# Graph neural network layers with edge sorting and segmented edge sums

A Trainium2 kernel in raw Bass, and a series of changes to it. Each change is traced through the code, then its result is given.

The kernel loads the edge list, counts and places edges per node with one-hot matmuls into PSUM, and sorts edges by scattering them to computed rows. Each layer then gathers table rows per sorted edge with indirect DMAs, scans them on Vector into running sums, stores those sums to DRAM and reads one row per node back. `update_nodes` multiplies the sums by weights on the tensor engine in chunks of seven node columns, while Scalar evacuates transposes and takes square roots and Vector adds, clamps and normalises. Many buffers are double or quadruple slots, and explicit semaphore counts order every engine and DMA; `run_rounds` emits a first round, a hardware loop and a last round. `Link` makes Vector wait for its own previous instruction where a result is read back.

## The inputs

The reference program's inputs, by name, type and shape:

~~~text
x: float32 [12500, 64]
src: int32 [200000]
dst: int32 [200000]
L0_gnn_W1: float32 [128, 128]
L0_gnn_b1: float32 [128]
L0_gnn_W2: float32 [128, 64]
L0_gnn_b2: float32 [64]
L1_gnn_W1_root: float32 [64, 64]
L1_gnn_W1_rel: float32 [64, 64]
L1_gnn_b1: float32 [64]
L1_gnn_W2_root: float32 [64, 64]
L1_gnn_W2_rel: float32 [64, 64]
L1_gnn_b2: float32 [64]
L2_gnn_W_src: float32 [64, 64]
L2_gnn_b_src: float32 [64]
L2_gnn_W_dst: float32 [64, 64]
L2_gnn_b_dst: float32 [64]
L3_gnn_W1: float32 [64, 64]
L3_gnn_W2: float32 [64, 64]
L3_gnn_W3: float32 [64, 64]
L3_gnn_W4: float32 [64, 1]
~~~

## The kernel

This version passes the check below. Parts that the changes do not touch are left out, as marked.

~~~python
import concourse.bass as bass
from concourse import mybir
from contextlib import ExitStack
F32 = mybir.dt.float32
BF16 = mybir.dt.bfloat16
I32 = mybir.dt.int32
ALU = mybir.AluOpType
ACT = mybir.ActivationFunctionType
AX = mybir.AxisListType
P = 128
N = 12500
D = 64
H = 128
E = 200000
GROUP = 17
BUFS = 4
AHEAD = BUFS - 1
EDGE_COLS = 1564
ROUNDS = EDGE_COLS // (BUFS * GROUP)
EDGES = P * EDGE_COLS
LAST_EDGES = E - (P - 1) * EDGE_COLS
NODE_COLS = (N + P - 1) // P
NODES = P * NODE_COLS
LAST_NODES = N - (NODE_COLS - 1) * P
NO_NODE = P * P - 1
CHUNK = 7
CHUNK_PAIRS = NODE_COLS // (2 * CHUNK)
DIGIT_BITS = 7
TILES = EDGES // P
BLOCKS = (TILES + P - 1) // P
LAST_TILES = TILES - (BLOCKS - 1) * P
LOW_AT, HIGH_AT, TURN_AT = 3, 8, 12
EPS = 1e-5
assert EDGE_COLS == BUFS * GROUP * ROUNDS and EDGES >= E and 0 < LAST_EDGES <= EDGE_COLS
assert NODE_COLS == 2 * CHUNK * CHUNK_PAIRS
class Link:
    def __init__(self, eng, sem):
        self.eng, self.sem, self.before, self.n = eng, sem, 0, 0
    def __call__(self, ins):
        self.n += 1
        ins.then_inc(self.sem, 1)
        self.eng.wait_ge(self.sem, self.before + self.n)
    def start_loop(self):
        self.done, self.n = self.before + self.n, 0
    def iteration(self, i, steps):
        self.before, self.n = self.done + i * steps, 0
    def end_loop(self, rounds, steps):
        assert self.n == steps, (self.n, steps)
        self.before, self.n = self.done + rounds * steps, 0
class Scope:
    def __init__(self, nc, ctx, prefix):
        self.nc, self.ctx, self.prefix, self.sems = nc, ctx, prefix, []
    def sb(self, name, shape, dtype):
        return self.ctx.enter_context(self.nc.sbuf_tensor(self.prefix + name, shape, dtype))
    def ps(self, name, shape, dtype):
        return self.ctx.enter_context(self.nc.psum_tensor(self.prefix + name, shape, dtype))
    def sem(self, name):
        if not self.sems:
            self.ctx.callback(self.clear)
        self.sems.append(self.nc.alloc_semaphore(self.prefix + name))
        return self.sems[-1]
    def clear(self):
        self.nc.clear_and_free_semaphores(self.sems)
        self.nc.all_engine_barrier()
def part_wait(eng):
    eng.nop(nofuse=True)
def wait_if(eng, sem, value):
    if not (isinstance(value, int) and value <= 0):
        eng.wait_ge(sem, value)
def run_rounds(eng, rounds, body):
    body(0)
    with eng.Fori(1, rounds - 1) as i:
        body(i)
    body(rounds - 1)
# ... lines 75 to 131 left out
        def _(pool):
            pool.iota(row_i[:, :], pattern=[[1, P]], base=0, channel_multiplier=0).then_inc(iota_done, 1)
            pool.iota(part_i[:, :], pattern=[[0, 1]], base=0, channel_multiplier=1).then_inc(iota_done, 1)
            pool.iota(pos_i[:, :], pattern=[[0, 1]], base=0, channel_multiplier=EDGE_COLS).then_inc(iota_done, 1)
# ... lines 136 to 150 left out
def load_edges(nc, cst, name, raw, keys, others, key_rows):
    with ExitStack() as ctx:
# ... lines 153 to 173 left out
        @block.scalar
        def _(act):
            load(act, 1, others)
        @block.gpsimd
        def _(pool):
            for k in range(2):
                pool.memset(tiles_i[k][:, BLOCKS - 1, :], NO_NODE).then_inc(padded, 1)
        @block.sync
        def _(sp):
            load(sp, 0, keys)
            sp.wait_ge(converted, 2)
            sp.dma_start(key_rows[0:(BLOCKS - 1) * P * P].rearrange("(b g p) -> g b p", b=BLOCKS - 1, p=P),
                         tiles_f[0][:, 0:BLOCKS - 1, :]).then_inc(rows_stored, 16)
            sp.dma_start(key_rows[(BLOCKS - 1) * P * P:EDGES].rearrange("(g p) -> g p", p=P),
                         tiles_f[0][0:LAST_TILES, BLOCKS - 1, :]).then_inc(rows_stored, 16)
            sp.wait_ge(rows_stored, 32)
        @block.tensor
        def _(pe):
            for k in range(2):
                pe.wait_ge(converted, 2)
                if k == 1:
                    pe.wait_ge(read_done, 1)
                for b in range(BLOCKS):
                    g = P if b < BLOCKS - 1 else LAST_TILES
                    last = nc.tensor.transpose(turned[:, b, 0:g], tiles_f[k][0:g, b, :], cst.ident[0:g, 0:g])
                last.then_inc(turned_done, 1)
# ... lines 200 to 209 left out
                    nc.vector.tensor_copy(raw.key_col[:, :], flat)
                nc.vector.tensor_copy(col_i[:, :], flat).then_inc(read_done, 1)
                dve.wait_ge(read_done, k + 1)
                if k == 0:
                    nc.vector.tensor_copy(raw.payload[:, :, 0], col_i[:, :])
                for digit, op, by in ((raw.low[k], ALU.bitwise_and, P - 1),
                                      (raw.high[k], ALU.logical_shift_right, DIGIT_BITS)):
                    link(nc.vector.tensor_scalar(digit_i[:, :], col_i[:, :], by, None, op))
                    link(nc.vector.tensor_copy(digit[:, :], digit_i[:, :]))
            link(nc.vector.scalar_tensor_tensor(out=table_row[:, :], in0=raw.low[1][:, :], scalar=float(NODE_COLS),
                                                in1=raw.high[1][:, :], op0=ALU.mult, op1=ALU.add))
            link(nc.vector.tensor_scalar(raw.payload[:, :, 1], table_row[:, :], float(NODES - 1), None, ALU.min))
def one_hot(nc, cst, out, digit, width):
    shape = [P, GROUP, width]
    return nc.vector.tensor_tensor(out, cst.row_b[:, 0:width].unsqueeze(1).to_broadcast(shape),
                             digit.unsqueeze(2).to_broadcast(shape), ALU.is_equal)
def count_edges(nc, cst, low, high, o):
    with ExitStack() as ctx:
        s = Scope(nc, ctx, "cnt_")
        one_low = s.sb("one_low", [P, 2, GROUP, P], BF16)
        one_high = s.sb("one_high", [P, 2, GROUP, NODE_COLS], BF16)
        zero_b = s.sb("zero_b", [P, P], BF16)
        counted = s.ps("counted", [P, NODE_COLS], F32)
        hot_ready, hot_free, zeroed, sums_done = s.sem("hot_ready"), s.sem("hot_free"), s.sem("zeroed"), s.sem("sums")
        block = ctx.enter_context(nc.Block())
        rounds = TILES // (2 * GROUP)
        @block.vector
        def _(dve):
            nc.vector.memset(zero_b[:, :], 0.0).then_inc(zeroed, 1)
            def round_(i):
                for b in range(2):
                    wait_if(dve, hot_free, i * 2 + b - 1)
                    at = bass.ds((i * 2 + b) * GROUP, GROUP)
                    one_hot(nc, cst, one_low[:, b, :, :], low[:, at], P)
                    one_hot(nc, cst, one_high[:, b, :, :], high[:, at], NODE_COLS).then_inc(hot_ready, 1)
            run_rounds(dve, rounds, round_)
            dve.wait_ge(sums_done, 1)
            nc.vector.tensor_copy(o.count[:, :], counted[:, :])
        @block.tensor
        def _(pe):
            pe.wait_ge(zeroed, 1)
            nc.tensor.matmul(counted[:, :], zero_b[:, :], zero_b[:, 0:NODE_COLS], start=True, stop=False)
            def round_(i):
                for b in range(2):
                    pe.wait_ge(hot_ready, i * 2 + b + 1)
                    for u in range(GROUP):
                        last = nc.tensor.matmul(counted[:, :], one_low[:, b, u, :], one_high[:, b, u, :],
                                                start=False, stop=False)
                    last.then_inc(hot_free, 1)
            run_rounds(pe, rounds, round_)
            nc.tensor.matmul(counted[:, :], zero_b[:, :], zero_b[:, 0:NODE_COLS], start=False, stop=True).then_inc(sums_done, 1)
def place_nodes(nc, cst, name, o):
    with ExitStack() as ctx:
        s = Scope(nc, ctx, name)
        total = s.sb("total", [P, NODE_COLS], F32)
        col_end = s.sb("col_end", [P, NODE_COLS], F32)
        has = s.sb("has", [P, NODE_COLS], F32)
        work = s.sb("work", [P, NODE_COLS], F32)
# ... lines 268 to 273 left out
        def _(pe):
            nc.tensor.matmul(within[:, :], cst.up_to[:, :], o.count[:, :], start=True, stop=True)
            nc.tensor.matmul(totals[:, :], cst.ones[:, :], o.count[:, :], start=True, stop=True).then_inc(prefix_done, 1)
        @block.scalar
        def _(act):
            act.wait_ge(degree_ready, 1)
            nc.scalar.activation(root[:, :], o.inv_root[:, :], ACT.Sqrt).then_inc(root_done, 1)
        @block.vector
        def _(dve):
            link = Link(dve, link_sem)
            nc.vector.tensor_scalar(o.inv_root[:, :], o.count[:, :], 1.0, None, ALU.max).then_inc(degree_ready, 1)
            link(nc.vector.tensor_scalar(has[:, :], o.count[:, :], 0.0, None, ALU.is_gt))
            dve.wait_ge(prefix_done, 1)
# ... lines 287 to 301 left out
def sort_edges(nc, cst, name, raw, nodes, key_rows, sorted_edges, fills=(), states=()):
    with ExitStack() as ctx:
# ... lines 304 to 331 left out
        def _(sp):
            flat = key_rows.rearrange("(a e) -> a e", a=1)
            sp.wait_ge(zeroed, 1)
            def round_(i):
                for b in range(2):
                    wait_if(sp, keys_free, i * 2 + b - 1)
                    piece = flat[:, bass.ds((i * 2 + b) * (GROUP * P), GROUP * P)]
                    sp.dma_start(keys[:, b, :, :].rearrange("p g e -> p (g e)"),
                                 piece.to_broadcast([P, GROUP * P])).then_inc(keys_in[b], 16)
                    for fill in fills:
                        view = fill[0:EDGES, :].rearrange("(p t) f -> p (t f)", p=P)
                        sp.dma_start(view[:, bass.ds((i * 2 + b) * (GROUP * H), GROUP * H)],
                                     zeros[:, :]).then_inc(filled, 16)
            run_rounds(sp, rounds, round_)
            for state, width in states:
                sp.dma_start(state[EDGES:EDGES + P, :], zeros[:, 0:width]).then_inc(filled, 16)
            wait_if(sp, filled, 16 * (len(fills) * rounds * 2 + len(states)))
        @block.gpsimd
        def _(pool):
            pool.memset(zeros[:, :], 0.0).then_inc(zeroed, 1)
            pool.iota(place_i[:, :], pattern=[[P, TILES]], base=0, channel_multiplier=0).then_inc(iota_done, 1)
            def round_(i):
                for b in range(2):
                    pool.wait_ge(target_ready, i * 2 + b + 1)
                    part_wait(pool)
                    for u in range(GROUP):
                        pool.indirect_dma_start(out=sorted_edges[:, :], out_offset=rows(target[:, b, u:u + 1]),
                                                in_=payload[:, b, u, :], in_offset=None).then_inc(scattered[b], 16)
            run_rounds(pool, rounds, round_)
            for b in range(2):
                pool.wait_ge(scattered[b], 16 * GROUP * rounds)
        @block.vector
        def _(dve):
# ... lines 365 to 371 left out
            def hot_high(group, b):
                one_hot(nc, cst, one_high[:, b, :, :], raw.high[0][:, bass.ds(group * GROUP, GROUP)],
                        NODE_COLS).then_inc(hot_ready, 1)
            hot_low(0, 0)
            hot_high(0, 0)
            dve.wait_ge(hot_ready, 1)
            link.start_loop()
            steps = 2
# ... lines 380 to 418 left out
            def round_(i):
                for b in range(2):
                    group = i * 2 + b
                    for u in range(GROUP):
                        v = b * GROUP + u
                        act.wait_ge(table_counted, group * GROUP + u + 1)
                        nc.scalar.copy(place[:, (v + 1) % 2, :], table).then_inc(table_ready, 1)
                        if u == TURN_AT and not (isinstance(i, int) and i == rounds - 1 and b == 1):
                            act.wait_ge(turned_done, group + 2)
                            nc.scalar.copy(low_t[:, 1 - b, :, :], turned[:, 0:GROUP, :]).then_inc(low_t_ready, 1)
# ... lines 429 to 479 left out
        def _(pool):
            if not from_sort:
                pool.memset(key_i[:, :], NO_NODE).then_inc(padded, 1)
                pool.memset(other_i[:, :], NO_NODE).then_inc(padded, 1)
        @block.sync
        def _(sp):
            if from_sort:
                sp.dma_start(pairs[:, :, :].rearrange("p t a -> p (t a)"),
                             sorted_edges.rearrange("(p t) a -> p (t a)", p=P)).then_inc(loaded, 16)
                return
            sp.wait_ge(padded, 2)
            cut = (P - 1) * EDGE_COLS
            for ends, at in ((keys, key_i), (others, other_i)):
                sp.dma_start(at[0:P - 1, :], ends[0:cut].rearrange("(p t) -> p t", p=P - 1)).then_inc(loaded, 16)
                sp.dma_start(at[P - 1:P, 0:LAST_EDGES],
                             ends[cut:E].rearrange("(a t) -> a t", a=1)).then_inc(loaded, 16)
# ... lines 496 to 537 left out
        def _(pe):
            pe.wait_ge(firsts_ready, 1)
            nc.tensor.matmul(first_rows, first_of[:, :], cst.ident[:, :], start=True, stop=True).then_inc(firsts_turned, 1)
            if unsorted is not None:
                pe.wait_ge(drops_ready, 1)
                nc.tensor.matmul(all_drops, cst.ones[:, :], drops[:, 0:1], start=True, stop=True).then_inc(drops_summed, 1)
def prepare_weights(nc, cst, w, args):
    (W1, b1, W2, b2, W1_root, W1_rel, g_b1, W2_root, W2_rel, g_b2, W_src, b_src, W_dst, b_dst,
     s_W1, s_W2, s_W3, s_W4) = args
    with ExitStack() as ctx:
# ... lines 548 to 570 left out
        def _(sp):
            for to, of in loads:
                sp.dma_start(to, of).then_inc(loaded, 16)
        @block.tensor
        def _(pe):
            pe.wait_ge(loaded, 16 * len(loads))
            for n in range(4):
                last = nc.tensor.transpose(turned[:, n, 0:D], sides[n][:, :], cst.ident[0:D, 0:D])
            last.then_inc(turned_done, 1)
            pe.wait_ge(w3_ready, 1)
            nc.tensor.matmul(v_ps[:, :], w4_wide[:, :], w3_t[0:D, :], start=True, stop=True).then_inc(v_done, 1)
        @block.vector
        def _(dve):
# ... lines 584 to 595 left out
            link(nc.vector.tensor_copy(w.degree_row[:, :], v_ps[:, :]))
def normalise(nc, link, act_part, out, x, t):
    wide = [P, CHUNK, D]
    part_wait(link.eng)
    link(nc.vector.reduce_sum(t.mean[:, :], x, AX.X))
    link(nc.vector.tensor_scalar(t.mean[:, :], t.mean[:, :], 1.0 / D, None, ALU.mult))
    link(nc.vector.tensor_tensor(t.centred[:, :, :], x, t.mean[:, :].unsqueeze(2).to_broadcast(wide), ALU.subtract))
    link(nc.vector.tensor_tensor(t.squares[:, :, :], t.centred[:, :, :], t.centred[:, :, :], ALU.mult))
    part_wait(link.eng)
    act_part(nc.vector.reduce_sum(t.var[:, :], t.squares[:, :, :], AX.X))
    link(nc.vector.reciprocal(t.std[:, :], t.std[:, :]))
    link(nc.vector.scalar_tensor_tensor(out=out, in0=t.centred[:, :, :], scalar=0.0,
                                        in1=t.std[:, :].unsqueeze(2).to_broadcast(wide), op0=ALU.max, op1=ALU.mult))
# ... lines 609 to 618 left out
def fill_starts(nc, cst, order, nodes, target_table, fill):
    with ExitStack() as ctx:
# ... lines 621 to 628 left out
        def _(sp):
            sp.dma_start(ends[:, :, :], target_table.rearrange("(p c) f -> p c f", p=P)).then_inc(loaded, 16)
        @block.vector
        def _(dve):
            def round_(j):
                for b in range(2):
                    wait_if(dve, scattered[b], j * (16 * CHUNK))
                    part_wait(dve)
                    nc.vector.tensor_copy(starts[:, b, :], nodes.start_row[:, bass.ds((j * 2 + b) * CHUNK, CHUNK)]).then_inc(starts_ready, 1)
            run_rounds(dve, CHUNK_PAIRS, round_)
        @block.gpsimd
# ... lines 640 to 651 left out
def first_layer_tables(nc, cst, w, order, nodes, x, x_sb, source_table, target_table, fill):
    with ExitStack() as ctx:
# ... lines 654 to 669 left out
        def _(pool):
            pool.memset(x_sb[:, last_col, :], 0.0).then_inc(padded, 1)
            def round_(j):
                for b in range(2):
                    pool.wait_ge(ends_ready, j * 2 + b + 1)
                    part_wait(pool)
                    for c in range(CHUNK):
                        pool.indirect_dma_start(out=fill[:, :], out_offset=rows(starts[:, b, c:c + 1]),
                                                in_=ends[:, b, c, 0:H], in_offset=None, bounds_check=EDGES - 1,
                                                oob_is_err=False).then_inc(scattered, 16)
# ... lines 680 to 684 left out
        def _(sp):
            sp.wait_ge(padded, 1)
            sp.dma_start(x_sb[:, 0:last_col, :], x[0:last_col * P, :].rearrange("(c p) f -> p c f", p=P)).then_inc(loaded, 16)
            sp.dma_start(x_sb[0:LAST_NODES, last_col, :], x[last_col * P:N, :]).then_inc(loaded, 16)
            def round_(j):
                for b in range(2):
                    sp.wait_ge(ends_ready, j * 2 + b + 1)
                    for table, half in ((target_table, 0), (source_table, 1)):
                        sp.dma_start(table.rearrange("(p c) f -> p c f", p=P)[:, bass.ds((j * 2 + b) * CHUNK, CHUNK), :],
                                     ends[:, b, :, half * H:half * H + H]).then_inc(stored, 16)
            run_rounds(sp, CHUNK_PAIRS, round_)
            sp.wait_ge(stored, 16 * NODE_COLS // CHUNK * 2)
        @block.scalar
        def _(act):
            def root(chunk):
                act.wait_ge(var_ready, chunk + 1)
                nc.scalar.activation(t.std[:, :], t.var[:, :], ACT.Sqrt, bias=cst.eps[:, 0:1], scale=1.0 / D).then_inc(std_ready, 1)
            root(0)
            def round_(j):
                for b in range(2):
                    act.wait_ge(turned_done, j * 2 + b + 1)
                    nc.scalar.copy(h_t[:, :, :], turned[:, 0:CHUNK, :]).then_inc(h_t_ready, 1)
                    if not (isinstance(j, int) and j == CHUNK_PAIRS - 1 and b == 1):
                        root(j * 2 + b + 1)
            run_rounds(act, CHUNK_PAIRS, round_)
        @block.tensor
        def _(pe):
            def round_(j):
                for b in range(2):
                    pe.wait_ge(h_ready, j * 2 + b + 1)
                    part_wait(pe)
                    for c in range(CHUNK):
                        last = nc.tensor.transpose(turned[:, c, :], h[:, b, c, :], cst.ident[:, :])
                    last.then_inc(turned_done, 1)
                    pe.wait_ge(h_t_ready, j * 2 + b + 1)
                    wait_if(pe, ends_ready, j * 2 + b)
                    for c in range(CHUNK):
                        last = nc.tensor.matmul(products[:, c, :], h_t[:, c, :], w.edge_in[:, :], start=True, stop=True)
                    last.then_inc(products_done, 1)
            run_rounds(pe, CHUNK_PAIRS, round_)
        @block.vector
        def _(dve):
            link = Link(dve, link_sem)
            def hidden(j, b):
                chunk = j * 2 + b
                at = bass.ds(chunk * CHUNK, CHUNK)
                def act_part(ins):
                    ins.then_inc(var_ready, 1)
                    dve.wait_ge(std_ready, chunk + 1)
                normalise(nc, link, act_part, h[:, b, :, :], x_sb[:, at, :], t)
                nc.vector.tensor_tensor(x_sb[:, at, :], x_sb[:, at, :], h[:, b, :, :], ALU.add).then_inc(h_ready, 1)
            dve.wait_ge(loaded, 32)
            hidden(0, 0)
            link.start_loop()
            def round_(j):
                link.iteration(j, 2 * 6)
                for b in range(2):
                    chunk = j * 2 + b
                    if not (isinstance(j, int) and j == CHUNK_PAIRS - 1 and b == 1):
                        hidden(j + b, 1 - b)
                    dve.wait_ge(products_done, chunk + 1)
                    wait_if(dve, stored, j * (16 * 2 * 2))
                    wait_if(dve, scattered, j * (16 * 2 * CHUNK))
                    part_wait(dve)
                    nc.vector.tensor_copy(ends[:, b, :, 0:H], products[:, 0:CHUNK, 0:H])
                    nc.vector.tensor_copy(starts[:, b, :], nodes.start_row[:, bass.ds(chunk * CHUNK, CHUNK)])
                    nc.vector.tensor_tensor(ends[:, b, :, H:2 * H], products[:, 0:CHUNK, H:2 * H],
                                            w.edge_bias[:, :].unsqueeze(1).to_broadcast([P, CHUNK, H]),
                                            ALU.add).then_inc(ends_ready, 1)
            run_rounds(dve, CHUNK_PAIRS, round_)
def sum_mlp_over_edges(nc, cst, name, order, table, state, fill, count=None):
    with ExitStack() as ctx:
        s = Scope(nc, ctx, name)
# ... lines 758 to 780 left out
        def _(sp):
            def load_ends(group, b):
                sp.dma_start(ends[:, b % 2, :, :].rearrange("p u f -> p (u f)"),
                             fill_v[:, bass.ds(group * (GROUP * H), GROUP * H)]).then_inc(ends_in[b % 2], 16)
            load_ends(0, 0)
            sp.wait_ge(cleared, 2)
            sp.wait_ge(ends_step, 1)
            load_ends(1, 1)
            def round_(i):
                for b in range(BUFS):
                    group = i * BUFS + b
                    if not past_end(i, b, 2):
                        sp.wait_ge(ends_step, (group + 1) * GROUP + 1)
                        load_ends(group + 2, b)
                    sp.wait_ge(scanned, (group + 1) * GROUP)
                    sp.dma_start(state_v[:, bass.ds(group * (GROUP * H), GROUP * H)],
                                 got[:, b, :, :].rearrange("p u f -> p (u f)")).then_inc(stored[b], 16)
# ... lines 798 to 801 left out
        def _(pool):
            gather_groups(pool, table, got, idx, idx_ready, stored, gathered)
            add_carry(pool, order, state, carry_sb, carry_ready, stored, carry_added)
        @block.scalar
        def _(act):
            def stage(group, b):
                nc.scalar.copy(idx[:, b % BUFS, :], order.gather_rows[:, bass.ds(group * GROUP, GROUP)]).then_inc(idx_ready, 1)
            def relu(group, b):
                act.wait_ge(added, group + 1)
                nc.scalar.activation(got[:, b % BUFS, :, :], got[:, b % BUFS, :, :], ACT.Relu).then_inc(rows_ready, 1)
            for group in range(AHEAD):
                stage(group, group)
            relu(0, 0)
            def round_(i):
                for b in range(BUFS):
                    group = i * BUFS + b
                    if not past_end(i, b, AHEAD):
                        act.wait_ge(scanned, group * GROUP + 1)
                        stage(group + AHEAD, b + AHEAD)
                    if not past_end(i, b, 1):
                        relu(group + 1, b + 1)
            run_rounds(act, ROUNDS, round_)
        @block.vector
        def _(dve):
            def fill_step(first, b, u):
                before = ends[:, b % 2, u - 1, :] if u else ends[:, 1 - b % 2, GROUP - 1, :]
                wait_if(dve, ends_step, first + u)
                nc.vector.scalar_tensor_tensor(
                    out=ends[:, b % 2, u, :], in0=before, scalar=order.same[:, bass.ds(first + u, 1)],
                    in1=ends[:, b % 2, u, :], op0=ALU.mult, op1=ALU.add).then_inc(ends_step, 1)
            def sum_step(first, b, u):
                before = got[:, b, u - 1, :] if u else got[:, (b - 1) % BUFS, GROUP - 1, :]
                wait_if(dve, scanned, first + u)
                nc.vector.scalar_tensor_tensor(
                    out=got[:, b, u, :], in0=before, scalar=order.same[:, bass.ds(first + u, 1)],
                    in1=got[:, b, u, :], op0=ALU.mult, op1=ALU.add).then_inc(scanned, 1)
            def add_ends(i, group, b):
                dve.wait_ge(gathered[b % BUFS], (i + b // BUFS + 1) * (16 * GROUP))
                dve.wait_ge(ends_step, (group + 1) * GROUP)
                nc.vector.tensor_tensor(got[:, b % BUFS, :, :], got[:, b % BUFS, :, :], ends[:, b % 2, :, :],
                                        ALU.add).then_inc(added, 1)
            nc.vector.memset(got[:, BUFS - 1, GROUP - 1, :], 0.0).then_inc(cleared, 1)
            nc.vector.memset(ends[:, 1, GROUP - 1, :], 0.0).then_inc(cleared, 1)
# ... lines 845 to 851 left out
            def round_(i):
                for b in range(BUFS):
                    group = i * BUFS + b
                    more = not past_end(i, b, 1)
                    if count is not None:
                        wait_if(dve, hot_free, group - 1)
                        at = bass.ds(group * GROUP, GROUP)
                        one_hot(nc, cst, one_low[:, b % 2, :, :], low[:, at], P)
                        one_hot(nc, cst, one_high[:, b % 2, :, :], high[:, at], NODE_COLS).then_inc(hot_ready, 1)
                    if more:
                        dve.wait_ge(ends_in[(b + 1) % 2], (i * 2 + (b + 1) // 2 + 1) * 16)
# ... lines 863 to 880 left out
                def round_(i):
                    for b in range(BUFS):
                        pe.wait_ge(hot_ready, i * BUFS + b + 1)
                        for u in range(GROUP):
                            last = nc.tensor.matmul(counted, one_low[:, b % 2, u, :], one_high[:, b % 2, u, :],
                                                    start=False, stop=False)
                        last.then_inc(hot_free, 1)
# ... lines 888 to 893 left out
    def round_(i):
        for b in range(BUFS):
            pool.wait_ge(idx_ready, i * BUFS + b + 1)
            wait_if(pool, stored[b], i * 16)
            part_wait(pool)
            for u in range(GROUP):
                pool.indirect_dma_start(out=got[:, b, u, :], out_offset=None, in_=table[:, :],
                                        in_offset=rows(idx[:, b, u:u + 1])).then_inc(gathered[b], 16)
# ... lines 902 to 909 left out
def sum_over_edges(nc, cst, name, order, table, state):
    with ExitStack() as ctx:
# ... lines 912 to 923 left out
        def _(sp):
            def round_(i):
                for b in range(BUFS):
                    group = i * BUFS + b
                    sp.wait_ge(scanned, (group + 1) * GROUP)
                    sp.dma_start(state_v[:, bass.ds(group * (GROUP * D), GROUP * D)],
                                 got[:, b, :, :].rearrange("p u f -> p (u f)")).then_inc(stored[b], 16)
            run_rounds(sp, ROUNDS, round_)
            for b in range(BUFS):
                sp.wait_ge(stored[b], 16 * ROUNDS)
        @block.gpsimd
        def _(pool):
            gather_groups(pool, table, got, idx, idx_ready, stored, gathered)
            add_carry(pool, order, state, carry_sb, carry_ready, stored, carry_added)
        @block.scalar
        def _(act):
            def stage(group, b):
                nc.scalar.copy(idx[:, b % BUFS, :], order.gather_rows[:, bass.ds(group * GROUP, GROUP)]).then_inc(idx_ready, 1)
            for group in range(AHEAD):
                stage(group, group)
            def round_(i):
                for b in range(BUFS):
                    group = i * BUFS + b
                    if not (isinstance(i, int) and i == ROUNDS - 1 and b + AHEAD >= BUFS):
                        act.wait_ge(scanned, group * GROUP + 1)
                        stage(group + AHEAD, b + AHEAD)
            run_rounds(act, ROUNDS, round_)
        @block.vector
        def _(dve):
            nc.vector.memset(got[:, BUFS - 1, GROUP - 1, :], 0.0).then_inc(cleared, 1)
            dve.wait_ge(cleared, 1)
            def round_(i):
                for b in range(BUFS):
                    first = (i * BUFS + b) * GROUP
                    dve.wait_ge(gathered[b], (i + 1) * (16 * GROUP))
                    for u in range(GROUP):
                        before = got[:, b, u - 1, :] if u else got[:, (b - 1) % BUFS, GROUP - 1, :]
                        nc.vector.scalar_tensor_tensor(
                            out=got[:, b, u, :], in0=before, scalar=order.same[:, bass.ds(first + u, 1)],
                            in1=got[:, b, u, :], op0=ALU.mult, op1=ALU.add).then_inc(scanned, 1)
                        dve.wait_ge(scanned, first + u + 1)
            run_rounds(dve, ROUNDS, round_)
            dve.wait_ge(carried, 1)
            nc.vector.tensor_copy(carry_sb[:, :], carry_ps[:, :]).then_inc(carry_ready, 1)
        @block.tensor
        def _(pe):
            pe.wait_ge(scanned, EDGE_COLS)
            nc.tensor.matmul(carry_ps[:, :], order.carry[:, :], got[:, BUFS - 1, GROUP - 1, :],
                             start=True, stop=True).then_inc(carried, 1)
def update_nodes(nc, cst, name, kind, sums, weights, nodes_of, w, x_sb, h_sb, tables, out=None):
    width = 2 * D if kind == "edge" else D
    with ExitStack() as ctx:
# ... lines 976 to 1004 left out
        def _(pool):
            def round_(j):
                for b in range(2):
                    pool.wait_ge(idx_ready, j * 2 + b + 1)
                    part_wait(pool)
                    for c in range(CHUNK):
                        for k, (order, state) in enumerate(sums):
                            pool.indirect_dma_start(out=sum_sb[:, b, k, c, :], out_offset=None, in_=state[:, :],
                                                    in_offset=rows(idx[:, b, k, c:c + 1])).then_inc(summed[b], 16)
            run_rounds(pool, rounds, round_)
        @block.sync
        def _(sp):
            if tables:
                def round_(j):
                    for b in range(2):
                        sp.wait_ge(table_ready, j * 2 + b + 1)
                        for k, table in enumerate(tables):
                            sp.dma_start(table.rearrange("(p c) f -> p c f", p=P)[:, bass.ds((j * 2 + b) * CHUNK, CHUNK), :],
                                         to_table[:, b, k, :, :]).then_inc(stored, 16)
                run_rounds(sp, rounds, round_)
                sp.wait_ge(stored, 16 * len(tables) * 2 * rounds)
            if out is not None:
                sp.wait_ge(table_ready, 2 * rounds)
                last_col = NODE_COLS - 1
                sp.dma_start(out[0:last_col * P, :].rearrange("(c p) f -> p c f", p=P), x_sb[:, 0:last_col, :]).then_inc(stored, 16)
                sp.dma_start(out[last_col * P:N, :], x_sb[0:LAST_NODES, last_col, :]).then_inc(stored, 16)
                sp.wait_ge(stored, 32)
        @block.scalar
        def _(act):
            def make_pair(j, b):
                chunk = j * 2 + b
                at = bass.ds(chunk * CHUNK, CHUNK)
                if kind == "edge":
                    return
                act.wait_ge(summed[b], (j + 1) * (16 * CHUNK * of_sums))
                wait_if(act, turned_done, chunk)
                if kind == "directed":
                    for c in range(CHUNK):
                        for k in range(2):
                            last = nc.scalar.activation(pair[:, c, k * D:k * D + D], sum_sb[:, b, k, c, :], ACT.Copy,
                                                        scale=nodes_of[k].inv_root[:, bass.ds(chunk * CHUNK + c, 1)])
                    last.then_inc(pair_ready, 1)
                else:
                    nc.scalar.copy(pair[:, :, 0:D], h_sb[:, at, :])
                    nc.scalar.copy(pair[:, :, D:2 * D], sum_sb[:, b, 0, :, :]).then_inc(pair_ready, 1)
            def take_turned_h(chunk):
                act.wait_ge(h_turned_done, chunk + 1)
                nc.scalar.copy(h_t[:, :, :], h_turned[:, 0:CHUNK, :]).then_inc(h_t_ready, 1)
            make_pair(0, 0)
            def round_(j):
                for b in range(2):
                    chunk = j * 2 + b
                    act.wait_ge(turned_done, chunk + 1)
                    nc.scalar.copy(pair_t[:, :, :], turned[:, 0:CHUNK, :]).then_inc(pair_t_ready, 1)
                    if not (isinstance(j, int) and j == rounds - 1 and b == 1):
                        make_pair(j + b, 1 - b)
                    if kind == "directed" and not (isinstance(j, int) and chunk == 0):
                        take_turned_h(chunk - 1)
                    if normal:
                        act.wait_ge(var_ready, chunk + 1)
                        nc.scalar.activation(t.std[:, :], t.var[:, :], ACT.Sqrt, bias=cst.eps[:, 0:1], scale=1.0 / D).then_inc(std_ready, 1)
            run_rounds(act, rounds, round_)
            if kind == "directed":
                take_turned_h(2 * rounds - 1)
        @block.tensor
        def _(pe):
            def step_product_of(chunk, b):
                pe.wait_ge(h_ready, chunk + 1)
                part_wait(pe)
                for c in range(CHUNK):
                    last = nc.tensor.transpose(h_turned[:, c, :], new_h[:, b, c, :], cst.ident[:, :])
# ... lines 1076 to 1100 left out
        def _(dve):
            link = Link(dve, link_sem)
            def stage_rows(b, at):
                part_wait(dve)
                for k, (order, state) in enumerate(sums):
                    last = nc.vector.tensor_copy(idx[:, b, k, :], nodes_of[order].end_row[:, at])
                last.then_inc(idx_ready, 1)
            if kind == "edge":
                link(nc.vector.tensor_tensor(degree[:, :], nodes_of[0].count[:, :], nodes_of[1].count[:, :], ALU.add))
            for b in range(2):
                stage_rows(b, slice(b * CHUNK, (b + 1) * CHUNK))
            def chunk_steps(j, b, more):
                chunk = j * 2 + b
                at = bass.ds(chunk * CHUNK, CHUNK)
                if kind == "edge":
                    dve.wait_ge(summed[b], (j + 1) * (16 * CHUNK * 2))
                    wait_if(dve, turned_done, chunk)
                    nc.vector.tensor_tensor(pair[:, :, :], sum_sb[:, b, 0, :, :], sum_sb[:, b, 1, :, :], ALU.add).then_inc(pair_ready, 1)
                dve.wait_ge(pair_ready, chunk + 1)
                if more:
                    stage_rows(b, bass.ds((chunk + 2) * CHUNK, CHUNK))
                by_degree = {"edge": (degree, w.edge_out_bias),
                             "step": (nodes_of[0].count, w.degree_row), "last": (nodes_of[0].count, w.degree_row)}
                if kind in by_degree:
                    count, row = by_degree[kind]
                    link(nc.vector.tensor_tensor(y[:, :, :], row[:, :].unsqueeze(1).to_broadcast(wide),
                                                 count[:, at].unsqueeze(2).to_broadcast(wide), ALU.mult))
                    bias = y[:, :, :]
                else:
                    row = {"conv1": w.conv_bias[0], "conv2": w.conv_bias[1], "directed": w.directed_bias}[kind]
                    bias = row[:, :].unsqueeze(1).to_broadcast(wide)
                dve.wait_ge(product_done, chunk + 1)
                nc.vector.tensor_tensor(y[:, :, :], product[:, 0:CHUNK, :], bias, ALU.add).then_inc(product_taken, 1)
                dve.wait_ge(product_taken, chunk + 1)
                if tables and kind != "directed":
                    wait_if(dve, stored, j * (16 * 2 * len(tables)))
                if kind in ("conv1", "step"):
                    ins = nc.vector.tensor_scalar(to_table[:, b, 0, :, :], y[:, :, :], 0.0, None, ALU.max)
                    ins.then_inc(table_ready, 1)
                    dve.wait_ge(table_ready, chunk + 1)
                    if kind == "conv1":
                        part_wait(dve)
                        link(nc.vector.tensor_copy(h_sb[:, at, :], to_table[:, b, 0, :, :]))
                    return
                if kind in ("conv2", "last"):
                    link(nc.vector.tensor_scalar(y[:, :, :], y[:, :, :], 0.0, None, ALU.max))
                ins = nc.vector.tensor_tensor(x_sb[:, at, :], x_sb[:, at, :], y[:, :, :], ALU.add)
                if kind == "last":
                    ins.then_inc(table_ready, 1)
                    dve.wait_ge(table_ready, chunk + 1)
                    return
                link(ins)
                def act_part(ins):
                    ins.then_inc(var_ready, 1)
                    dve.wait_ge(std_ready, chunk + 1)
                to_h = new_h[:, b, :, :] if kind == "directed" else h_sb[:, at, :]
                normalise(nc, link, act_part, to_h, x_sb[:, at, :], t)
                if kind == "edge":
                    part_wait(dve)
                    nc.vector.tensor_copy(to_table[:, b, 0, :, :], h_sb[:, at, :]).then_inc(table_ready, 1)
                elif kind == "conv2":
                    for k in range(2):
                        last = nc.vector.tensor_tensor(to_table[:, b, k, :, :], h_sb[:, at, :],
                                                       nodes_of[k].inv_root[:, at].unsqueeze(2).to_broadcast(wide), ALU.mult)
                    last.then_inc(table_ready, 1)
                elif kind == "directed":
                    part_wait(dve)
                    nc.vector.tensor_copy(h_sb[:, at, :], new_h[:, b, :, :]).then_inc(h_ready, 1)
                    if not (isinstance(j, int) and chunk == 0):
                        first_step(chunk - 1, 1 - b, j + b - 1)
            def first_step(chunk, b, j):
                at = bass.ds(chunk * CHUNK, CHUNK)
                wait_if(dve, table_ready, chunk)
                part_wait(dve)
                nc.vector.tensor_tensor(step_y[:, :, :], w.degree_row[:, :].unsqueeze(1).to_broadcast(wide),
                                        nodes_of[0].count[:, at].unsqueeze(2).to_broadcast(wide),
                                        ALU.mult).then_inc(step_bias, 1)
                dve.wait_ge(step_bias, chunk + 1)
                dve.wait_ge(step_done, chunk + 1)
                nc.vector.tensor_tensor(step_y[:, :, :], step_product[:, 0:CHUNK, :], step_y[:, :, :], ALU.add).then_inc(step_taken, 1)
                dve.wait_ge(step_taken, chunk + 1)
                wait_if(dve, stored, j * (16 * 2))
                part_wait(dve)
                nc.vector.tensor_scalar(to_table[:, b, 0, :, :], step_y[:, :, :], 0.0, None, ALU.max).then_inc(table_ready, 1)
            steps = {"edge": 2 * 8, "conv1": 2, "conv2": 2 * 8, "directed": 2 * 7, "step": 2, "last": 4}[kind]
            link.start_loop()
            def round_(j):
                link.iteration(j, steps)
                for b in range(2):
                    chunk_steps(j, b, not (isinstance(j, int) and j == rounds - 1))
# ... lines 1191 to 1194 left out
def graph_layers(nc, x, src, dst, *weights_and_out):
    weights, out = weights_and_out[:-1], weights_and_out[-1]
    def dram(name, shape, dtype=F32):
        return nc.dram_tensor(name, shape, dtype, kind="Internal").ap()
# ... lines 1199 to 1253 left out
_INS = ['x', 'src', 'dst', 'L0_gnn_W1', 'L0_gnn_b1', 'L0_gnn_W2', 'L0_gnn_b2', 'L1_gnn_W1_root', 'L1_gnn_W1_rel',
        'L1_gnn_b1', 'L1_gnn_W2_root', 'L1_gnn_W2_rel', 'L1_gnn_b2', 'L2_gnn_W_src', 'L2_gnn_b_src', 'L2_gnn_W_dst',
        'L2_gnn_b_dst', 'L3_gnn_W1', 'L3_gnn_W2', 'L3_gnn_W3', 'L3_gnn_W4']
def kernel(**inputs):
# ... lines 1258 to 1263 left out
    for name in _INS:
        a = _np.ascontiguousarray(inputs[name])
        arrays[f"in_{name}_dram"] = a
        args.append(nc.dram_tensor(f"in_{name}_dram", a.shape, _mybir.dt.from_np(a.dtype), kind="ExternalInput").ap())
    out = nc.dram_tensor("out_0_dram", (N, D), F32, kind="ExternalOutput").ap()
# ... lines 1269 to 1272 left out
~~~

## The check

Each version is built for the chip and then run in the instruction-level simulator with its race detector on. The run must end, and the outputs must be finite and agree with the reference within bounds. A version can fail by a data race (a PSUM bank conflict among them), a semaphore race, a deadlock, NaN or inf, wrong values, a read of memory that it has not written, or a refusal by the build. The simulator fills memory that was never written with NaN and refuses most reads of bytes that still belong to an earlier tile.

## Change 1, to the kernel above

~~~diff
--- before.py
+++ after.py
@@ -29,6 +29,7 @@
 TILES = EDGES // P
 BLOCKS = (TILES + P - 1) // P
 LAST_TILES = TILES - (BLOCKS - 1) * P
+ACT_COLS = 5
 LOW_AT, HIGH_AT, TURN_AT = 3, 8, 12
 EPS = 1e-5
 assert EDGE_COLS == BUFS * GROUP * ROUNDS and EDGES >= E and 0 < LAST_EDGES <= EDGE_COLS
@@ -219,8 +220,8 @@
             link(nc.vector.scalar_tensor_tensor(out=table_row[:, :], in0=raw.low[1][:, :], scalar=float(NODE_COLS),
                                                 in1=raw.high[1][:, :], op0=ALU.mult, op1=ALU.add))
             link(nc.vector.tensor_scalar(raw.payload[:, :, 1], table_row[:, :], float(NODES - 1), None, ALU.min))
-def one_hot(nc, cst, out, digit, width):
-    shape = [P, GROUP, width]
+def one_hot(nc, cst, out, digit, width, columns=GROUP):
+    shape = [P, columns, width]
     return nc.vector.tensor_tensor(out, cst.row_b[:, 0:width].unsqueeze(1).to_broadcast(shape),
                              digit.unsqueeze(2).to_broadcast(shape), ALU.is_equal)
 def count_edges(nc, cst, low, high, o):
@@ -229,22 +230,49 @@
         one_low = s.sb("one_low", [P, 2, GROUP, P], BF16)
         one_high = s.sb("one_high", [P, 2, GROUP, NODE_COLS], BF16)
         zero_b = s.sb("zero_b", [P, P], BF16)
+        low_f, high_f = s.sb("low_f", [P, TILES], F32), s.sb("high_f", [P, TILES], F32)
+        off = s.sb("off", [P, ACT_COLS, P + NODE_COLS], BF16)
         counted = s.ps("counted", [P, NODE_COLS], F32)
         hot_ready, hot_free, zeroed, sums_done = s.sem("hot_ready"), s.sem("hot_free"), s.sem("zeroed"), s.sem("sums")
+        floats_ready, off_ready, act_hot_ready = s.sem("floats"), s.sem("off"), s.sem("act_hot")
         block = ctx.enter_context(nc.Block())
         rounds = TILES // (2 * GROUP)
+        dve_cols = GROUP - ACT_COLS
         @block.vector
         def _(dve):
             nc.vector.memset(zero_b[:, :], 0.0).then_inc(zeroed, 1)
+            nc.vector.tensor_copy(low_f[:, :], low[:, :])
+            nc.vector.tensor_copy(high_f[:, :], high[:, :]).then_inc(floats_ready, 1)
             def round_(i):
                 for b in range(2):
                     wait_if(dve, hot_free, i * 2 + b - 1)
-                    at = bass.ds((i * 2 + b) * GROUP, GROUP)
-                    one_hot(nc, cst, one_low[:, b, :, :], low[:, at], P)
-                    one_hot(nc, cst, one_high[:, b, :, :], high[:, at], NODE_COLS).then_inc(hot_ready, 1)
+                    at = bass.ds((i * 2 + b) * GROUP, dve_cols)
+                    one_hot(nc, cst, one_low[:, b, 0:dve_cols, :], low[:, at], P, dve_cols)
+                    one_hot(nc, cst, one_high[:, b, 0:dve_cols, :], high[:, at], NODE_COLS, dve_cols).then_inc(hot_ready, 1)
             run_rounds(dve, rounds, round_)
             dve.wait_ge(sums_done, 1)
             nc.vector.tensor_copy(o.count[:, :], counted[:, :])
+        @block.scalar
+        def _(act):
+            act.wait_ge(floats_ready, 1)
+            def round_(i):
+                for b in range(2):
+                    group = i * 2 + b
+                    wait_if(act, act_hot_ready, group)
+                    part_wait(act)
+                    for u in range(ACT_COLS):
+                        at = bass.ds(group * GROUP + dve_cols + u, 1)
+                        nc.scalar.activation(off[:, u, 0:P], cst.row_b[:, :], ACT.Square, bias=low_f[:, at], scale=-1.0)
+                        last = nc.scalar.activation(off[:, u, P:P + NODE_COLS], cst.row_b[:, 0:NODE_COLS], ACT.Square,
+                                                    bias=high_f[:, at], scale=-1.0)
+                    last.then_inc(off_ready, 1)
+                    act.wait_ge(off_ready, group + 1)
+                    wait_if(act, hot_free, group - 1)
+                    part_wait(act)
+                    nc.scalar.activation(one_low[:, b, dve_cols:GROUP, :], off[:, :, 0:P], ACT.Relu, bias=cst.ones[:, 0:1], scale=-1.0)
+                    nc.scalar.activation(one_high[:, b, dve_cols:GROUP, :], off[:, :, P:P + NODE_COLS], ACT.Relu,
+                                         bias=cst.ones[:, 0:1], scale=-1.0).then_inc(act_hot_ready, 1)
+            run_rounds(act, rounds, round_)
         @block.tensor
         def _(pe):
             pe.wait_ge(zeroed, 1)
@@ -696,16 +724,12 @@
             sp.wait_ge(stored, 16 * NODE_COLS // CHUNK * 2)
         @block.scalar
         def _(act):
-            def root(chunk):
-                act.wait_ge(var_ready, chunk + 1)
-                nc.scalar.activation(t.std[:, :], t.var[:, :], ACT.Sqrt, bias=cst.eps[:, 0:1], scale=1.0 / D).then_inc(std_ready, 1)
-            root(0)
             def round_(j):
                 for b in range(2):
+                    act.wait_ge(var_ready, j * 2 + b + 1)
+                    nc.scalar.activation(t.std[:, :], t.var[:, :], ACT.Sqrt, bias=cst.eps[:, 0:1], scale=1.0 / D).then_inc(std_ready, 1)
                     act.wait_ge(turned_done, j * 2 + b + 1)
                     nc.scalar.copy(h_t[:, :, :], turned[:, 0:CHUNK, :]).then_inc(h_t_ready, 1)
-                    if not (isinstance(j, int) and j == CHUNK_PAIRS - 1 and b == 1):
-                        root(j * 2 + b + 1)
             run_rounds(act, CHUNK_PAIRS, round_)
         @block.tensor
         def _(pe):
@@ -725,23 +749,19 @@
         @block.vector
         def _(dve):
             link = Link(dve, link_sem)
-            def hidden(j, b):
-                chunk = j * 2 + b
-                at = bass.ds(chunk * CHUNK, CHUNK)
-                def act_part(ins):
-                    ins.then_inc(var_ready, 1)
-                    dve.wait_ge(std_ready, chunk + 1)
-                normalise(nc, link, act_part, h[:, b, :, :], x_sb[:, at, :], t)
-                nc.vector.tensor_tensor(x_sb[:, at, :], x_sb[:, at, :], h[:, b, :, :], ALU.add).then_inc(h_ready, 1)
             dve.wait_ge(loaded, 32)
-            hidden(0, 0)
             link.start_loop()
+            steps = 2 * 6
             def round_(j):
-                link.iteration(j, 2 * 6)
+                link.iteration(j, steps)
                 for b in range(2):
                     chunk = j * 2 + b
-                    if not (isinstance(j, int) and j == CHUNK_PAIRS - 1 and b == 1):
-                        hidden(j + b, 1 - b)
+                    at = bass.ds(chunk * CHUNK, CHUNK)
+                    def act_part(ins):
+                        ins.then_inc(var_ready, 1)
+                        dve.wait_ge(std_ready, chunk + 1)
+                    normalise(nc, link, act_part, h[:, b, :, :], x_sb[:, at, :], t)
+                    nc.vector.tensor_tensor(x_sb[:, at, :], x_sb[:, at, :], h[:, b, :, :], ALU.add).then_inc(h_ready, 1)
                     dve.wait_ge(products_done, chunk + 1)
                     wait_if(dve, stored, j * (16 * 2 * 2))
                     wait_if(dve, scattered, j * (16 * 2 * CHUNK))
~~~

The change splits the one-hot columns in `count_edges` between Vector and Scalar, and makes `first_layer_tables` normalise each chunk in its own iteration instead of one ahead. Two things are to be checked: whether the matmuls into `counted` read columns `dve_cols:GROUP` only after Scalar has written them, and whether the waits on `var_ready`, `std_ready`, `turned_done` and `products_done` can all be met in the new order.

Vector now writes columns 0 to 11 of each half, and its second `one_hot` raises `hot_ready`. Columns 12 to 16 come only from Scalar's Relus, the second of which raises `act_hot_ready`. The tensor block is unchanged: in group 0 it passes `pe.wait_ge(hot_ready, i * 2 + b + 1)` at a count of 1, then runs `for u in range(GROUP)` over all 17 columns. Only Scalar itself waits on `act_hot_ready`. Vector needs two operations after its copies to open the wait; Scalar needs ten squares, a wait on `off_ready` and a Relu before column 12 exists. Nothing holds the matmul of `u` = 12 until then, so it reads `one_low` bytes this tensor has not written and an earlier one still owns.

In `first_layer_tables`, chunk c runs `var_ready`, `std_ready`, `h_ready`, `turned_done`, `h_t_ready`, `products_done`, `ends_ready`, each to c + 1 and each raised from the one before. No engine waits for a later chunk, and six links per half match `2 * 6`. This order can be met; the unwritten read in `count_edges` remains.

Verdict: it reads memory that it has not written, or goes out of bounds.

Result: the version read memory that it had not written, or went out of bounds.

~~~text
RuntimeError: Attempt to read data for sbuf tensor cnt_one_low (id: 43) accessed memory that's potentially conflicting with
  - ld_tiles_i0 (line 55, 
~~~

## Change 2, to the kernel above

~~~diff
--- before.py
+++ after.py
@@ -29,6 +29,7 @@
 TILES = EDGES // P
 BLOCKS = (TILES + P - 1) // P
 LAST_TILES = TILES - (BLOCKS - 1) * P
+ACT_COLS = 5
 LOW_AT, HIGH_AT, TURN_AT = 3, 8, 12
 EPS = 1e-5
 assert EDGE_COLS == BUFS * GROUP * ROUNDS and EDGES >= E and 0 < LAST_EDGES <= EDGE_COLS
@@ -219,8 +220,8 @@
             link(nc.vector.scalar_tensor_tensor(out=table_row[:, :], in0=raw.low[1][:, :], scalar=float(NODE_COLS),
                                                 in1=raw.high[1][:, :], op0=ALU.mult, op1=ALU.add))
             link(nc.vector.tensor_scalar(raw.payload[:, :, 1], table_row[:, :], float(NODES - 1), None, ALU.min))
-def one_hot(nc, cst, out, digit, width):
-    shape = [P, GROUP, width]
+def one_hot(nc, cst, out, digit, width, columns=GROUP):
+    shape = [P, columns, width]
     return nc.vector.tensor_tensor(out, cst.row_b[:, 0:width].unsqueeze(1).to_broadcast(shape),
                              digit.unsqueeze(2).to_broadcast(shape), ALU.is_equal)
 def count_edges(nc, cst, low, high, o):
@@ -229,22 +230,49 @@
         one_low = s.sb("one_low", [P, 2, GROUP, P], BF16)
         one_high = s.sb("one_high", [P, 2, GROUP, NODE_COLS], BF16)
         zero_b = s.sb("zero_b", [P, P], BF16)
+        low_f, high_f = s.sb("low_f", [P, TILES], F32), s.sb("high_f", [P, TILES], F32)
+        off = s.sb("off", [P, ACT_COLS, P + NODE_COLS], BF16)
         counted = s.ps("counted", [P, NODE_COLS], F32)
         hot_ready, hot_free, zeroed, sums_done = s.sem("hot_ready"), s.sem("hot_free"), s.sem("zeroed"), s.sem("sums")
+        floats_ready, off_ready, act_hot_ready = s.sem("floats"), s.sem("off"), s.sem("act_hot")
         block = ctx.enter_context(nc.Block())
         rounds = TILES // (2 * GROUP)
+        dve_cols = GROUP - ACT_COLS
         @block.vector
         def _(dve):
             nc.vector.memset(zero_b[:, :], 0.0).then_inc(zeroed, 1)
+            nc.vector.tensor_copy(low_f[:, :], low[:, :])
+            nc.vector.tensor_copy(high_f[:, :], high[:, :]).then_inc(floats_ready, 1)
             def round_(i):
                 for b in range(2):
                     wait_if(dve, hot_free, i * 2 + b - 1)
-                    at = bass.ds((i * 2 + b) * GROUP, GROUP)
-                    one_hot(nc, cst, one_low[:, b, :, :], low[:, at], P)
-                    one_hot(nc, cst, one_high[:, b, :, :], high[:, at], NODE_COLS).then_inc(hot_ready, 1)
+                    at = bass.ds((i * 2 + b) * GROUP, dve_cols)
+                    one_hot(nc, cst, one_low[:, b, 0:dve_cols, :], low[:, at], P, dve_cols)
+                    one_hot(nc, cst, one_high[:, b, 0:dve_cols, :], high[:, at], NODE_COLS, dve_cols).then_inc(hot_ready, 1)
             run_rounds(dve, rounds, round_)
             dve.wait_ge(sums_done, 1)
             nc.vector.tensor_copy(o.count[:, :], counted[:, :])
+        @block.scalar
+        def _(act):
+            act.wait_ge(floats_ready, 1)
+            def round_(i):
+                for b in range(2):
+                    group = i * 2 + b
+                    wait_if(act, act_hot_ready, group)
+                    part_wait(act)
+                    for u in range(ACT_COLS):
+                        at = bass.ds(group * GROUP + dve_cols + u, 1)
+                        nc.scalar.activation(off[:, u, 0:P], cst.row_b[:, :], ACT.Square, bias=low_f[:, at], scale=-1.0)
+                        last = nc.scalar.activation(off[:, u, P:P + NODE_COLS], cst.row_b[:, 0:NODE_COLS], ACT.Square,
+                                                    bias=high_f[:, at], scale=-1.0)
+                    last.then_inc(off_ready, 1)
+                    act.wait_ge(off_ready, group + 1)
+                    wait_if(act, hot_free, group - 1)
+                    part_wait(act)
+                    nc.scalar.activation(one_low[:, b, dve_cols:GROUP, :], off[:, :, 0:P], ACT.Relu, bias=cst.ones[:, 0:1], scale=-1.0)
+                    nc.scalar.activation(one_high[:, b, dve_cols:GROUP, :], off[:, :, P:P + NODE_COLS], ACT.Relu,
+                                         bias=cst.ones[:, 0:1], scale=-1.0).then_inc(act_hot_ready, 1)
+            run_rounds(act, rounds, round_)
         @block.tensor
         def _(pe):
             pe.wait_ge(zeroed, 1)
@@ -252,6 +280,7 @@
             def round_(i):
                 for b in range(2):
                     pe.wait_ge(hot_ready, i * 2 + b + 1)
+                    pe.wait_ge(act_hot_ready, i * 2 + b + 1)
                     for u in range(GROUP):
                         last = nc.tensor.matmul(counted[:, :], one_low[:, b, u, :], one_high[:, b, u, :],
                                                 start=False, stop=False)
@@ -1117,9 +1146,9 @@
                     wait_if(dve, turned_done, chunk)
                     nc.vector.tensor_tensor(pair[:, :, :], sum_sb[:, b, 0, :, :], sum_sb[:, b, 1, :, :], ALU.add).then_inc(pair_ready, 1)
                 dve.wait_ge(pair_ready, chunk + 1)
-                if more:
+                if sums and more:
                     stage_rows(b, bass.ds((chunk + 2) * CHUNK, CHUNK))
-                by_degree = {"edge": (degree, w.edge_out_bias),
+                by_degree = {"edge": (degree, w.edge_out_bias), "first": (nodes_of[0].count, w.degree_row),
                              "step": (nodes_of[0].count, w.degree_row), "last": (nodes_of[0].count, w.degree_row)}
                 if kind in by_degree:
                     count, row = by_degree[kind]
@@ -1132,9 +1161,9 @@
                 dve.wait_ge(product_done, chunk + 1)
                 nc.vector.tensor_tensor(y[:, :, :], product[:, 0:CHUNK, :], bias, ALU.add).then_inc(product_taken, 1)
                 dve.wait_ge(product_taken, chunk + 1)
-                if tables and kind != "directed":
+                if tables:
                     wait_if(dve, stored, j * (16 * 2 * len(tables)))
-                if kind in ("conv1", "step"):
+                if kind in ("conv1", "first", "step"):
                     ins = nc.vector.tensor_scalar(to_table[:, b, 0, :, :], y[:, :, :], 0.0, None, ALU.max)
                     ins.then_inc(table_ready, 1)
                     dve.wait_ge(table_ready, chunk + 1)
@@ -1153,8 +1182,7 @@
                 def act_part(ins):
                     ins.then_inc(var_ready, 1)
                     dve.wait_ge(std_ready, chunk + 1)
-                to_h = new_h[:, b, :, :] if kind == "directed" else h_sb[:, at, :]
-                normalise(nc, link, act_part, to_h, x_sb[:, at, :], t)
+                normalise(nc, link, act_part, h_sb[:, at, :], x_sb[:, at, :], t)
                 if kind == "edge":
                     part_wait(dve)
                     nc.vector.tensor_copy(to_table[:, b, 0, :, :], h_sb[:, at, :]).then_inc(table_ready, 1)
~~~

The change splits the `count_edges` one-hots between Vector and Scalar, and in `update_nodes` adds kind `"first"`, widens the `stored` wait to every kind with tables, and sends `normalise` output to `h_sb`. Two things are to be checked: whether `new_h` is written before kind `"directed"` reads it, and whether the `stored` count awaited in `chunk_steps` is reachable from the `first_step` calls already issued.

The deleted line `to_h = new_h[:, b, :, :] if kind == "directed" else h_sb[:, at, :]` chose where `normalise` put its result. The call now writes `h_sb[:, at, :]`, while the `"directed"` branch still issues `nc.vector.tensor_copy(h_sb[:, at, :], new_h[:, b, :, :])`. In chunk 0 Vector goes from `normalise` straight to that copy, so it reads `new_h` with its producer gone: bytes the tensor has not written. The copy carries the `h_ready` increment, so the transposes in `step_product_of` read `new_h` only after it. On a chip the copy would also replace the normalised rows by leftovers.

`if tables:` now makes `"directed"` wait for `j * (16 * 2 * len(tables))`. `first_step(chunk - 1, 1 - b, j + b - 1)` ends each later `chunk_steps`, so at chunk 2 only chunk 0 has raised `table_ready`. Sync has then stored 16 per table against 32 awaited and itself waits for `table_ready` 2, which Vector cannot raise. That second fault, a deadlock, starts at `j` = 1; at `j` = 0 no wait is emitted, so the read of `new_h` is met first.

Verdict: it reads memory that it has not written, or goes out of bounds.

Result: the version read memory that it had not written, or went out of bounds.

~~~text
RuntimeError: Attempt to read data for sbuf tensor nd_new_h (id: 244) accessed memory that's potentially conflicting with
  - ne_to_table (line 55, 
~~~

## Change 3, to the kernel above

~~~diff
--- before.py
+++ after.py
@@ -29,6 +29,7 @@
 TILES = EDGES // P
 BLOCKS = (TILES + P - 1) // P
 LAST_TILES = TILES - (BLOCKS - 1) * P
+ACT_COLS = 5
 LOW_AT, HIGH_AT, TURN_AT = 3, 8, 12
 EPS = 1e-5
 assert EDGE_COLS == BUFS * GROUP * ROUNDS and EDGES >= E and 0 < LAST_EDGES <= EDGE_COLS
@@ -219,8 +220,8 @@
             link(nc.vector.scalar_tensor_tensor(out=table_row[:, :], in0=raw.low[1][:, :], scalar=float(NODE_COLS),
                                                 in1=raw.high[1][:, :], op0=ALU.mult, op1=ALU.add))
             link(nc.vector.tensor_scalar(raw.payload[:, :, 1], table_row[:, :], float(NODES - 1), None, ALU.min))
-def one_hot(nc, cst, out, digit, width):
-    shape = [P, GROUP, width]
+def one_hot(nc, cst, out, digit, width, columns=GROUP):
+    shape = [P, columns, width]
     return nc.vector.tensor_tensor(out, cst.row_b[:, 0:width].unsqueeze(1).to_broadcast(shape),
                              digit.unsqueeze(2).to_broadcast(shape), ALU.is_equal)
 def count_edges(nc, cst, low, high, o):
@@ -229,22 +230,49 @@
         one_low = s.sb("one_low", [P, 2, GROUP, P], BF16)
         one_high = s.sb("one_high", [P, 2, GROUP, NODE_COLS], BF16)
         zero_b = s.sb("zero_b", [P, P], BF16)
+        low_f, high_f = s.sb("low_f", [P, TILES], F32), s.sb("high_f", [P, TILES], F32)
+        off = s.sb("off", [P, ACT_COLS, P + NODE_COLS], BF16)
         counted = s.ps("counted", [P, NODE_COLS], F32)
         hot_ready, hot_free, zeroed, sums_done = s.sem("hot_ready"), s.sem("hot_free"), s.sem("zeroed"), s.sem("sums")
+        floats_ready, off_ready, act_hot_ready = s.sem("floats"), s.sem("off"), s.sem("act_hot")
         block = ctx.enter_context(nc.Block())
         rounds = TILES // (2 * GROUP)
+        dve_cols = GROUP - ACT_COLS
         @block.vector
         def _(dve):
             nc.vector.memset(zero_b[:, :], 0.0).then_inc(zeroed, 1)
+            nc.vector.tensor_copy(low_f[:, :], low[:, :])
+            nc.vector.tensor_copy(high_f[:, :], high[:, :]).then_inc(floats_ready, 1)
             def round_(i):
                 for b in range(2):
                     wait_if(dve, hot_free, i * 2 + b - 1)
-                    at = bass.ds((i * 2 + b) * GROUP, GROUP)
-                    one_hot(nc, cst, one_low[:, b, :, :], low[:, at], P)
-                    one_hot(nc, cst, one_high[:, b, :, :], high[:, at], NODE_COLS).then_inc(hot_ready, 1)
+                    at = bass.ds((i * 2 + b) * GROUP, dve_cols)
+                    one_hot(nc, cst, one_low[:, b, 0:dve_cols, :], low[:, at], P, dve_cols)
+                    one_hot(nc, cst, one_high[:, b, 0:dve_cols, :], high[:, at], NODE_COLS, dve_cols).then_inc(hot_ready, 1)
             run_rounds(dve, rounds, round_)
             dve.wait_ge(sums_done, 1)
             nc.vector.tensor_copy(o.count[:, :], counted[:, :])
+        @block.scalar
+        def _(act):
+            act.wait_ge(floats_ready, 1)
+            def round_(i):
+                for b in range(2):
+                    group = i * 2 + b
+                    wait_if(act, act_hot_ready, group)
+                    part_wait(act)
+                    for u in range(ACT_COLS):
+                        at = bass.ds(group * GROUP + dve_cols + u, 1)
+                        nc.scalar.activation(off[:, u, 0:P], cst.row_b[:, :], ACT.Square, bias=low_f[:, at], scale=-1.0)
+                        last = nc.scalar.activation(off[:, u, P:P + NODE_COLS], cst.row_b[:, 0:NODE_COLS], ACT.Square,
+                                                    bias=high_f[:, at], scale=-1.0)
+                    last.then_inc(off_ready, 1)
+                    act.wait_ge(off_ready, group + 1)
+                    wait_if(act, hot_free, group - 1)
+                    part_wait(act)
+                    nc.scalar.activation(one_low[:, b, dve_cols:GROUP, :], off[:, :, 0:P], ACT.Relu, bias=cst.ones[:, 0:1], scale=-1.0)
+                    nc.scalar.activation(one_high[:, b, dve_cols:GROUP, :], off[:, :, P:P + NODE_COLS], ACT.Relu,
+                                         bias=cst.ones[:, 0:1], scale=-1.0).then_inc(act_hot_ready, 1)
+            run_rounds(act, rounds, round_)
         @block.tensor
         def _(pe):
             pe.wait_ge(zeroed, 1)
@@ -252,6 +280,7 @@
             def round_(i):
                 for b in range(2):
                     pe.wait_ge(hot_ready, i * 2 + b + 1)
+                    pe.wait_ge(act_hot_ready, i * 2 + b + 1)
                     for u in range(GROUP):
                         last = nc.tensor.matmul(counted[:, :], one_low[:, b, u, :], one_high[:, b, u, :],
                                                 start=False, stop=False)
~~~

The change has Vector build the first `dve_cols` one-hot columns of each `count_edges` group and Scalar the other `ACT_COLS`, by a square and a relu through `off`. Two things are to be checked: whether `hot_ready`, `act_hot_ready` and `hot_free` order every write to `one_low` and `one_high` against the matmuls, and whether the Scalar columns hold exactly one on a match and zero elsewhere in BF16.

`dve_cols` is 12, so Vector writes columns 0 to 11 and Scalar 12 to 16 of each half: the writers never overlap. For group g the tensor engine waits for `hot_ready` and `act_hot_ready` at g + 1, each raised by the engine's last write of that group. Before refilling half `b`, both writers wait for `hot_free` at g - 1, meaning groups 0 to g - 2 are done, and g - 2 was that half's last user. The increment sits on the seventeenth matmul, and the Trainium skill's "PSUM — Partial Sum Buffer" says matmuls complete in program order and Vector and Scalar queues are strict FIFO. Every write to `one_low` and `one_high` is ordered. `floats_ready`, raised by the second copy, covers `low_f` and `high_f`, and Scalar's own waits on `off_ready` and `act_hot_ready` put the Relus after the squares and the next squares after the Relus.

Digits and row indices are integers from 0 to 127, exact in BF16. Scalar squares digit minus index: 0 on a match, 1 for a neighbour, at least 4 beyond. The skill's "ScalarE: Activation LUTs" budgets square and relu at 1 ULP, far inside BF16's rounding at 1, and rounding larger squares leaves them above 1. `ACT.Relu` of one minus that gives exactly 1 on a match and 0 elsewhere.

Verdict: it passes the check.

Result: the version passed the check.
